# Transformer layer: rotary causal attention, layer norms, two-expert routed feed-forward

A Trainium2 kernel in raw Bass, and a series of changes to it. Each change is traced through the code, then its result is given.

The attention phase runs a list of steps in three sections: `before`, a loop body repeated `B - 1` times, and a tail. All engines walk the same list, and three PSUM slots rotate under the semaphores `filled` (slot written) and `left` (slot consumed). Inside it, the rotated queries and keys of the next batch are summed into `rope` and split into three parts in five steps shared by several engines. Those steps are counted by `split_chain`, five per table and ten per batch; the sync engine then stores `parts` to DRAM and loads them as operand stacks. A second phase runs the experts over the scattered token rows.

## The inputs

The reference program's inputs, by name, type and shape:

~~~text
L0_attn_x: float32 [4, 1024, 128]
L0_attn_Wq: float32 [128, 128]
L0_attn_Wk: float32 [128, 128]
L0_attn_Wv: float32 [128, 128]
L0_attn_Wo: float32 [128, 128]
L0_ffn_Wr: float32 [128, 8]
L0_ffn_W1: float32 [8, 128, 512]
L0_ffn_W2: float32 [8, 512, 128]
~~~

## The kernel

This version passes the check below. Parts that the changes do not touch are left out, as marked.

~~~python
from contextlib import ExitStack
import numpy as np
import concourse.bass as bass
from concourse import mybir
F32 = mybir.dt.float32
BF16 = mybir.dt.bfloat16
U32 = mybir.dt.uint32
ALU = mybir.AluOpType
ACT = mybir.ActivationFunctionType
AX = mybir.AxisListType
P = 128
D = 128
H = 16
DK = D // H
G = 4
NG = H // G
NEG = -3.0e38
EPS = 1e-5
SHIFT_AT = 96
SLOTS = 3
RING = 4
def score_items():
    out = []
    for half in range(2):
        for j in range(4 * half + 4):
            w = 512 - max(0, P * j - 512 * half)
            out += [(half, j, (0, 1, 2, 3))] if w <= 256 else [(half, j, (0, 1)), (half, j, (2, 3))]
    return out
def max_items():
    out = []
    for i in range(8):
        if i < 2:
            out.append((0, i, (0, 1, 2, 3)))
        elif i < 4:
            out += [(0, i, (0, 1)), (0, i, (2, 3))]
        else:
            out += [(1, i, (h,)) for h in range(G)]
    return out
E_ITEMS = score_items()
M_ITEMS = max_items()
NE, NM = len(E_ITEMS), len(M_ITEMS)
M_HALF = sum(1 for m in M_ITEMS if m[0] == 0)
E_HALF = sum(1 for e in E_ITEMS if e[0] == 0)
DIAGONAL = [j >= 4 * half for half, j, _ in E_ITEMS]
PV_GROUPS = sorted({(half, j) for half, j, _ in E_ITEMS})
PV_LAST = [max(n for n, e in enumerate(E_ITEMS) if e[:2] == g) for g in PV_GROUPS]
GROUP_OF = [PV_GROUPS.index(e[:2]) for e in E_ITEMS]
PV_PARTS = [1 if j == 0 else GROUP_OF.count(n) for n, (_, j) in enumerate(PV_GROUPS)]
NPV = len(PV_GROUPS)
IN_SLOT = ("E", "M", "MT", "N", "P", "AT", "O", "XT", "LG", "CT", "D")
LEAD = 7
M_FIXED = 120
LN_STEPS, CHOICE_STEPS, RANK_STEPS = 6, 24, 16
def maxima_of(db, g):
    items = [("M", db, g, m) for m in range(NM)]
    return items[:M_HALF + 3] + [("MT", db, g, 0)] + items[M_HALF + 3:]
def frame(db, g, maxima, extra, start=0, stop=NE, late=0):
    e_work = [0 if e < start + late else (512 - max(0, P * j - 512 * half)) * len(heads)
              for e, (half, j, heads) in enumerate(E_ITEMS[:stop])]
    m_work = [P * (M_ITEMS[m][1] + 1) * len(M_ITEMS[m][2]) + M_FIXED if kind == "M" else M_FIXED
              for kind, _, _, m in maxima]
    steps, n = [], 0
    for e in range(start, stop):
        share = sum(e_work[start:e + 1]) / sum(e_work[start:])
        while n < len(maxima) and sum(m_work[:n + 1]) <= share * sum(m_work) + 1:
            steps.append(maxima[n])
            n += 1
        steps.append(("E", db, g, e))
        steps += extra.get(e, [])
    return steps
def output_steps(db, g, first):
    before = {} if first else {2: [("C", *unit_before(db, g), 1)], 4: [("N", *unit_before(db, g), 1)]}
    if (db, g) == (1, 1):
        before[NE - 1] = [("MT", 1, 2, 1)]
    if not first and (db, g) != (0, 2):
        before[1] = [("MT", db, g, 1)]
    return {8: [("C", db, g, 0)], 10: [("N", db, g, 0)], **before}
def unit_before(db, g):
    return (db, g - 1) if g else (db - 1, NG - 1)
def merge(*plans):
    out = {}
    for plan in plans:
        for e, steps in plan.items():
            out[e] = out.get(e, []) + steps
    return out
def projection_plan():
    p = lambda *ms: [("P", 1, 0, m) for m in ms]
    split = lambda which, i: [("G", 1, which, i)]
    return {0: p(0), 1: p(1), 2: p(2), 4: split(0, 0), 5: p(3) + split(0, 1), 6: split(0, 2), 7: p(4) + split(0, 3),
            8: split(0, 4) + [("SQ", 1, 0, 0)], 9: split(1, 0), 10: split(1, 1), 11: split(1, 2) + p(5),
            12: split(1, 3), 13: split(1, 4) + [("SQ", 1, 0, 1), ("SK", 1, 0, 0)]}
def ending(db):
    one = lambda kind, m=0: (kind, db, 0, m)
    ln = [one("L", i) for i in range(LN_STEPS)]
    choice = [one("R", i) for i in range(CHOICE_STEPS)]
    rank = [one("K", i) for i in range(RANK_STEPS)]
    scatter = [one("S", t) for t in range(8)]
    frame0 = {5: [one("AT")], 7: [one("O")], 8: ln[0:3], 11: ln[3:5], 13: ln[5:6], 15: [one("XT")], 16: [one("LG")],
              17: choice[0:6], 18: choice[6:12], 19: choice[12:18]}
    frame1 = merge({0: choice[18:24], 2: [one("CT")], 17: [one("F")]},
                   {3 + i: rank[4 * i:4 * i + 4] for i in range(4)}, {7 + t: [scatter[t]] for t in range(8)})
    return frame0, frame1
def laid(*units):
    return [("V", 1, g, 0) for g in units]
def numbered(steps):
    out, n = [], 0
    steps = steps + [("D", 0, 0, i) for i in range(-sum(x[0] in IN_SLOT for x in steps) % SLOTS)]
    for step in steps:
        out.append((*step, n))
        n += step[0] in IN_SLOT
    return out, n
def units_2_3(last):
    if last:
        weights = {5: [("W2", 0, 0, 0)]}
        return frame(0, 2, maxima_of(0, 3), merge(output_steps(0, 2, False), weights)) + frame(0, 3, [], output_steps(0, 3, False))
    return (frame(0, 2, maxima_of(0, 3), merge(output_steps(0, 2, False), projection_plan()))
            + frame(0, 3, maxima_of(1, 0), merge(output_steps(0, 3, False), {
                0: [("SK", 1, 1, 0)], 6: laid(0), 7: laid(1), 8: laid(2), 10: [("SK", 1, 2, 0)]}), late=3))
def units_0_1():
    end0, end1 = ending(0)
    own = {6: [("SK", 1, 3, 0)], 8: laid(3)}
    return (frame(1, 0, maxima_of(1, 1), merge(output_steps(1, 0, False), end0, own))
            + frame(1, 1, maxima_of(1, 2), merge(output_steps(1, 1, False), end1)))
def steps_before():
    steps = [("P", 1, 0, m) for m in range(3)] + [("G", 1, 0, i) for i in range(5)] + [("SQ", 1, 0, 0)]
    steps += [("P", 1, 0, 3), ("P", 1, 0, 4)] + [("G", 1, 1, i) for i in range(5)] + [("SQ", 1, 0, 1)]
    steps += [("SK", 1, g, 0) for g in range(NG)] + [("P", 1, 0, 5)] + laid(*range(NG))
    first, second = maxima_of(1, 0), maxima_of(1, 1)
    extra = output_steps(1, 0, True)
    steps += first[:M_HALF + LEAD]
    steps += frame(1, 0, first[M_HALF + LEAD:], extra, stop=E_HALF)
    steps += second[:3] + [("MT", 1, 0, 1)] + second[3:LEAD]
    steps += frame(1, 0, second[LEAD:], extra, start=E_HALF)
    steps += frame(1, 1, maxima_of(1, 2), output_steps(1, 1, False))
    return numbered(steps)
def steps_of_batch(last):
    if not last:
        return numbered([("X", 1, 0, 0)] + units_2_3(False) + units_0_1())
    one = lambda kind, m=0: (kind, 0, 0, m)
    end = [("C", 0, NG - 1, 1), ("N", 0, NG - 1, 1), one("AT"), one("O")] + [one("L", i) for i in range(LN_STEPS)]
    end += [one("XT"), one("LG")] + [one("R", i) for i in range(CHOICE_STEPS)] + [one("CT")]
    end += [one("K", i) for i in range(RANK_STEPS)] + [one("S", t) for t in range(8)]
    return numbered(units_2_3(True) + end)
def build(nc, x, Wq, Wk, Wv, Wo, Wr, W1, W2, cos, sin, out):
    B, S, _ = x.shape
    E, _, F = W1.shape
    NT = S // P
    FC = F // P
    T = B * NT
    NTILES = 2 * T + E
    REGION = (T + 1) * P
    RT, RT_CNT = CHOICE_STEPS + RANK_STEPS, 17
    DW = D + 2
    SCALE = float(DK) ** -0.5
    assert S == 1024 and D == P and F == 512 and E == 8
    before, n_before = steps_before()
    body, n_body = steps_of_batch(False)
    tail, _ = steps_of_batch(True)
    assert n_before % SLOTS == 0 and n_body % SLOTS == 0
    ctx = ExitStack()
    with ctx:
        def sb(name, shape, dt=F32):
            return ctx.enter_context(nc.sbuf_tensor(name, shape, dt))
        def sem(name):
            return ctx.enter_context(nc.semaphore(name))
        slot = [ctx.enter_context(nc.psum_tensor(f"slot{i}", [P, 2, 512], F32)) for i in range(SLOTS)]
        opsum = [ctx.enter_context(nc.psum_tensor(f"opsum{i}", [P, 512], F32)) for i in range(2)]
# ... lines 168 to 185 left out
        x_rows = nc.dram_tensor("x_rows", ((E + 1) * REGION, DW), F32).ap()
        y_rows = nc.dram_tensor("y_rows", ((NTILES + E) * P, D), F32).ap()
        w2s = sb("w2s", [P, E, FC, D])
        attention = ctx.enter_context(ExitStack())
        def sb(name, shape, dt=F32):
            return attention.enter_context(nc.sbuf_tensor(name, shape, dt))
# ... lines 192 to 227 left out
        q_dram = nc.dram_tensor("q_dram", (B, H, 3, DK, S), BF16).ap()
        k_dram = nc.dram_tensor("k_dram", (B, H, 5, DK, S), BF16).ap()
# ... lines 230 to 239 left out
        vaug_done = sem("vaug_done")
        split_chain = sem("split_chain")
        parts_out = sem("parts_out")
        stack_in = [sem(f"stack_in{g}") for g in range(NG)]
        mparts_done = sem("mparts_done")
# ... lines 245 to 260 left out
        x1_kept = sem("x1_kept")
        x1_free = sem("x1_free")
        run_zero = sem("run_zero")
        x1_done = sem("x1_done")
# ... lines 265 to 275 left out
        N_TABLE = 17 + E
        N_CONSTS = 16 + 2 * NG
        phase = ctx.enter_context(ExitStack())
        block = phase.enter_context(nc.Block())
        def sections(eng, do):
            do(-1, before)
            with eng.Fori(0, B - 1) as b:
                do(b, body)
            do(B - 1, tail)
        def slot_of(b, n):
            if isinstance(b, int) and b < 0:
                return n % SLOTS, n // SLOTS
            return n % SLOTS, n_before // SLOTS + n // SLOTS + b * (n_body // SLOTS)
        def taken(eng, b, steps, kind, db, g, m):
            n = next(x[4] for x in steps if x[:4] == (kind, db, g, m))
            s, used = slot_of(b, n)
            eng.wait_ge(left[s], used + 1)
        def place(heads, h, w):
            return h % 2, (h // 2) * w if len(heads) == G else 0
        def width(half, j):
            return 512 - max(0, P * j - 512 * half)
        def tokens(b):
            return slice(NT * b, NT * b + NT) if isinstance(b, int) else bass.ds(b * NT, NT)
        def bc(s_):
            return s_.unsqueeze(2).to_broadcast([P, s_.shape[1], D])
        def norm_squares(pool, k, y, sq):
            pool.wait_ge(dve_chain, 4 * k + 3)
            nc.gpsimd.tensor_tensor(sq, y, y, ALU.mult).then_inc(ln_sq, 1)
        def norm_power(pool, k):
            pool.wait_ge(ln_var, k + 1)
            nc.gpsimd.tensor_tensor(stat[:, 3, :], stat[:, 0, :], neg_half[:, :], ALU.pow).then_inc(ln_pow, 1)
# ... lines 307 to 324 left out
        def split_step(eng, ops, bb, which, m):
            if m:
                eng.wait_ge(split_chain, 5 * (2 * bb + which) + m)
            if m == 0:
                ops.tensor_tensor(rope, tcos[:, :], tsin[:, :], ALU.add).then_inc(split_chain, 1)
            elif m == 2:
                ops.tensor_tensor(rest[:, :], rope, parts[:, which, 0, :], ALU.subtract).then_inc(split_chain, 1)
            else:
                ops.tensor_tensor(parts[:, which, 2, :], rest[:, :], parts[:, which, 1, :], ALU.subtract
                                  ).then_inc(split_chain, 1)
        @block.sync
        def _(sp):
# ... lines 337 to 343 left out
            def store_parts(bb, which):
                sp.wait_ge(split_chain, 5 * (2 * bb + which + 1))
                dram = (q_dram, k_dram)[which]
                for at in range(dram.shape[2]):
                    sp.dma_start(dram[bb, :, at], parts[:, which, at % 3, :]).then_inc(parts_out, 16)
            def load_stack(bb, g):
                sp.wait_ge(parts_out, 128 * bb + 128)
                heads = slice(G * g, G * g + G)
                for r in range(3):
                    rows = slice(3 * DK * r, 3 * DK * (r + 1))
                    q_src = q_dram[bb, heads].rearrange("h n d s -> (n d) h s")
                    for half in range(2):
                        sp.dma_start(stq[g][rows, half, :, :],
                                     q_src[:, :, 512 * half:512 * half + 512]).then_inc(stack_in[g], 16)
                    sp.dma_start(stk[g][rows, :, :],
                                 k_dram[bb, heads, r:r + 3].rearrange("h n d s -> (n d) h s")).then_inc(stack_in[g], 16)
            def shift_rows(u, g, half):
                sp.wait_ge(mparts_done, 2 * u + half + 1)
                for part in range(3):
                    sp.dma_start(stq[g][SHIFT_AT + part:SHIFT_AT + part + 1, half, :, :],
                                 mparts[:, half, part, :]).then_inc(mrow_in[half], 16)
# ... lines 365 to 368 left out
            def section(b, steps):
                for kind, db, g, m, n in steps:
                    if kind == "SQ":
                        store_parts(b + db, m)
                    if kind == "SK":
                        if steps is before:
                            sp.wait_ge(zeroed[g], 2)
                        else:
                            sp.wait_ge(pv_done, 1 + NPV * (NG * b + g + 1))
                        load_stack(b + db, g)
                    if kind == "MT":
                        shift_rows(NG * (b + db) + g, g, m)
                    if kind == "W2":
                        sp.wait_ge(pv_done, 1 + NPV * (NG * b + 2))
                        sp.dma_start(w2s[:, :, :, :], W2.rearrange("e (c p) h -> p e c h", p=P)).then_inc(w2_in, 16)
# ... lines 384 to 389 left out
        def _(pe):
# ... lines 391 to 393 left out
            def pv_group(b, steps, db, g, n, part):
# ... lines 395 to 398 left out
                if part == 0:
                    taken(pe, b, steps, "E", db, g, PV_LAST[n])
                if first == 0 and DIAGONAL[PV_LAST[n]]:
                    pe.wait_ge(masked, sum(DIAGONAL) * u + sum(DIAGONAL[:PV_LAST[n] + 1]))
# ... lines 403 to 414 left out
            def fill(b, steps, kind, db, g, m, n):
                s, used = slot_of(b, n)
                ps = slot[s]
                if not (steps is before and n < SLOTS):
                    pe.wait_ge(left[s], used)
                at = lambda t: ps[:, t // 4, P * (t % 4):P * (t % 4) + P]
                if kind == "P" and m == 0:
                    for t in range(NT):
                        src = xall[:, t, :] if steps is before else xnext[:, t, :]
                        if steps is not before and t == 0:
                            pe.wait_ge(xnext_done, b + 1)
                        mm = nc.tensor.transpose(at(t), src, ident[:, :])
                elif kind == "P":
                    if m == 1:
                        taken(pe, b, steps, "P", 1, 0, 0)
                        pe.wait_ge(w_in, 96)
                        pe.wait_ge(wrot, 4)
# ... lines 432 to 440 left out
                elif kind == "M":
                    half, i, heads = M_ITEMS[m]
                    if m == 0:
                        pe.wait_ge(stack_in[g], 16 * 9 * (b + db + 1))
                        if steps is before and g == 0:
                            pe.wait_ge(consts, N_CONSTS)
                    keys = P * (i + 1)
                    for h in heads:
                        for c in range(0, keys, 512):
# ... lines 450 to 452 left out
                            mm = nc.tensor.matmul(ps[:, bank, col:col + w], stq[g][0:SHIFT_AT, half, h, P * (i % 4):P * (i % 4) + P],
                                                  stk[g][0:SHIFT_AT, h, c:c + w], start=True, stop=not diag,
                                                  skip_group_check=True)
                            if diag:
                                mm = nc.tensor.matmul(ps[:, bank, col + w - P:col + w], identb[:, :], maskb[:, :],
                                                      start=False, stop=True, skip_group_check=True)
                elif kind == "MT":
                    taken(pe, b, steps, "M", db, g, NM - 1 if m else M_HALF - 1)
                    mm = nc.tensor.transpose(ps[0:16, 0, 0:P], negm[:, g % 2, m, :], ident[:, :])
                elif kind == "E":
# ... lines 463 to 475 left out
                elif kind == "AT":
                    taken(pe, b, steps, "N", 0, NG - 1, 1)
                    for t in range(NT):
                        mm = nc.tensor.transpose(at(t), attn[:, t, :], ident[:, :])
# ... lines 480 to 483 left out
                elif kind == "LG":
                    taken(pe, b, steps, "XT", 0, 0, 0)
                    pe.wait_ge(wr_in, 16)
                    for t in range(NT):
# ... lines 488 to 495 left out
                elif kind == "O":
                    taken(pe, b, steps, "AT", 0, 0, 0)
                    for t in range(NT):
                        mm = nc.tensor.matmul(at(t), attnT[:, P * t:P * t + P], wo[:, :], start=True, stop=True,
# ... lines 500 to 504 left out
            def section(b, steps):
                waiting = []
                for kind, db, g, m, n in steps:
                    if kind == "C":
                        while waiting and waiting[0] < (db, g, NPV if m else 4):
                            pv_group(b, steps, *waiting.pop(0))
                    if kind not in IN_SLOT:
                        continue
                    if kind == "E":
                        while waiting:
                            wdb, wg, group, part = waiting[0]
                            item = PV_LAST[group]
                            late = part == 1 or DIAGONAL[item] and PV_PARTS[group] == 1
                            if NE * (NG * (db - wdb) + g - wg) + m - item < 2 + late:
                                break
                            pv_group(b, steps, *waiting.pop(0))
                    fill(b, steps, kind, db, g, m, n)
                    if kind == "E":
                        if m in PV_LAST:
                            group = PV_LAST.index(m)
                            waiting += [(db, g, group, part) for part in range(PV_PARTS[group])]
                for group in waiting:
                    pv_group(b, steps, *group)
            sections(pe, section)
        @block.scalar
        def _(act):
            act.sem_inc(osb_done, 2)
            def section(b, steps):
                for kind, db, g, m, n in steps:
                    s, used = slot_of(b, n)
                    flat = slot[s][:, :, :].rearrange("p a c -> p (a c)")
                    if kind == "P" and m == 0:
                        act.wait_ge(filled[s], used + 1)
                        nc.scalar.activation(xT[:, :], flat, ACT.Copy).then_inc(left[s], 1)
                    if kind == "P" and m == 5:
                        act.wait_ge(filled[s], used + 1)
                        if steps is not before:
                            act.wait_ge(vaug_done, NG * (b + 1))
                        nc.scalar.activation(vraw[:, :, :].rearrange("p a c -> p (a c)"), flat,
                                             ACT.Copy).then_inc(left[s], 1)
                    if kind == "E":
                        half, j, heads = E_ITEMS[m]
                        if not (steps is before and g == 0 and m < RING):
                            e = m - RING
                            act.wait_ge(pv_done, 2 + NPV * (NG * (b + db) + g + e // NE) + GROUP_OF[e % NE])
                        act.wait_ge(filled[s], used + 1)
                        wide = width(half, j) * len(heads) // 2
                        nc.scalar.activation(probs[m % RING][:, :, 0:wide], slot[s][:, :, 0:wide], ACT.Exp,
                                             scale=SCALE).then_inc(left[s], 1)
                    if kind == "C":
                        act.wait_ge(pv_done, 1 + NPV * (NG * (b + db) + g) + (NPV if m else 4))
                        nc.scalar.activation(osb[:, m, :], opsum[m][:, :], ACT.Copy).then_inc(osb_done, 1)
                    if kind == "G" and m in (1, 3):
                        act.wait_ge(split_chain, 5 * (2 * (b + db) + g) + m)
                        nc.scalar.activation(parts[:, g, m // 2, :], rope if m == 1 else rest[:, :],
                                             ACT.Copy).then_inc(split_chain, 1)
                    if kind == "R" and m == 2:
                        act.wait_ge(rt_chain, RT * b + 2)
                        nc.scalar.activation(rt[1][:, :, :], rt[0][:, :, :], ACT.Exp).then_inc(rt_exp, 1)
                    if kind == "XT":
                        act.wait_ge(x1_done, b + 1)
                        nc.scalar.activation(x1[1][:, :, 0:D], x1[0][:, :, 0:D], ACT.Copy).then_inc(x1_twin, 1)
                    if kind in ("AT", "XT"):
                        act.wait_ge(filled[s], used + 1)
                        nc.scalar.activation(attnT[:, :], flat, ACT.Copy).then_inc(left[s], 1)
            sections(act, section)
        @block.vector
        def _(dve):
            two_ones = float(np.array([0x3F803F80], np.uint32).view(np.float32)[0])
            keys = [stk[g].rearrange("p h k -> p (h k)").bitcast(F32) for g in range(NG)]
            def stack_keys(g):
                nc.vector.memset(keys[g], 0.0).then_inc(keys_zeroed, 1)
                dve.wait_ge(keys_zeroed, g + 1)
                nc.vector.memset(keys[g][SHIFT_AT:SHIFT_AT + 3, :], two_ones).then_inc(zeroed[g], 1)
            stack_keys(0)
            dve.wait_ge(w_in, 96)
            for w, r in ((wq, wqr), (wk, wkr)):
                pair = w[:, :].rearrange("p (c two) -> p c two", two=2)
                rot = r[:, :].rearrange("p (c two) -> p c two", two=2)
                nc.vector.tensor_scalar(rot[:, :, 0], pair[:, :, 1], -1.0, None, ALU.mult).then_inc(wrot, 1)
                nc.vector.tensor_copy(rot[:, :, 1], pair[:, :, 0]).then_inc(wrot, 1)
            def section(b, steps):
                for kind, db, g, m, n in steps:
                    s, used = slot_of(b, n)
                    ps = slot[s]
                    flat = ps[:, :, :].rearrange("p a c -> p (a c)")
                    if kind == "P" and 1 <= m < 5:
                        dve.wait_ge(filled[s], used + 1)
                        if m in (1, 3) and not (steps is before and m == 1):
                            which = (m - 3) // 2
                            dve.wait_ge(split_chain, 5 * (2 * (b + db) + which) + 1)
                        if m % 2:
                            nc.vector.tensor_tensor(tcos[:, :], flat, cosT[:, :], ALU.mult).then_inc(left[s], 1)
                        else:
                            nc.vector.tensor_tensor(tsin[:, :], flat, sinT[:, :], ALU.mult).then_inc(left[s], 1)
                    if kind == "SQ" and steps is before and m == 1:
                        for unit in range(1, NG):
                            stack_keys(unit)
                    if kind == "G" and m % 2 == 0 and steps is before:
                        if m == 0:
                            taken(dve, b, steps, "P", 1, 0, 2 * g + 1)
                            taken(dve, b, steps, "P", 1, 0, 2 * g + 2)
                        split_step(dve, nc.vector, b + db, g, m)
                    if kind == "M":
                        half, i, heads = M_ITEMS[m]
                        dve.wait_ge(filled[s], used + 1)
                        keys = P * (i + 1)
                        out_ = negm[:, g % 2, half, :].rearrange("p (j a q) -> p a j q", a=2, j=2)
                        q = i % 4
                        if len(heads) == G:
                            src = ps[:, :, 0:2 * keys].rearrange("p a (j k) -> p a j k", j=2)
                            dst = out_[:, :, :, q]
                        elif len(heads) == 2:
                            src = ps[:, :, 0:keys]
                            dst = out_[:, :, heads[0] // 2, q]
                        else:
                            src = flat[:, 0:keys]
                            dst = out_[:, heads[0] % 2, heads[0] // 2, q:q + 1]
                        nc.vector.tensor_reduce(dst, src, AX.X, ALU.max, negate=True).then_inc(left[s], 1)
                    if kind == "MT":
                        dve.wait_ge(filled[s], used + 1)
                        if not (steps is before and g == 0):
                            dve.wait_ge(mparts_done, 2 * (NG * (b + db) + g - 1) + m + 1)
                        nc.vector.tensor_copy(mrow[:, m, :], ps[0:16, 0, 0:P]).then_inc(left[s], 1)
                    if kind == "N":
                        u = NG * (b + db) + g
                        dve.wait_ge(filled[s], used + 1)
                        view = ps[:, 0, :].rearrange("p (t h c) -> p t h c", t=4, h=G)
                        nc.vector.reciprocal(rsum[:, m, :, :], view[:, :, :, DK]).then_inc(dve_recip, 1)
                        dve.wait_ge(dve_recip, 2 * u + m + 1)
                        nc.vector.tensor_tensor(
# ... lines 636 to 642 left out
                    if kind == "L":
                        if m == 0:
                            taken(dve, b, steps, "O", 0, 0, 0)
                        layer_norm(dve, b, res, sq, m)
                        if m == LN_STEPS - 1:
                            dve.wait_ge(x1_free, b + 1)
                            nc.vector.tensor_tensor(x1[0][:, :, 0:D], res, bc(stat[:, 3, :]), ALU.mult).then_inc(x1_done, 1)
                    if kind == "LG":
# ... lines 651 to 653 left out
                    if kind == "R":
                        if m == 0:
                            taken(dve, b, steps, "LG", 0, 0, 0)
                        choose(b, m)
                        if m == 0:
                            dve.wait_ge(x1_done, b + 1)
                            settled()
                            nc.vector.tensor_copy(xall[:, tokens(b), :], x1[0][:, :, 0:D]).then_inc(x1_kept, 1)
                    if kind == "CT":
# ... lines 663 to 665 left out
                    if kind == "K":
                        if m == 0:
                            taken(dve, b, steps, "CT", 0, 0, 0)
                        rank(b, m)
                    if kind == "X":
                        dve.wait_ge(x_rest_in, 16)
                        dve.wait_ge(vaug_done, NG * (b + 1))
                        settled()
                        nc.vector.tensor_copy(xnext[:, :, :], xall[:, tokens(b + 1), :]).then_inc(xnext_done, 1)
                    if kind == "D":
                        dve.wait_ge(filled[s], used + 1)
                        dve.sem_inc(left[s], 1)
            def settled():
                dve.sem_inc(dve_settled, 1)
            def over_experts(s_):
                return s_.unsqueeze(2).to_broadcast([P, s_.shape[1], E])
            def over_tiles(s_):
                return s_.unsqueeze(1).to_broadcast([P, NT, E])
# ... lines 684 to 749 left out
                def step(ins):
                    done[0] += 1
                    ins.then_inc(table_done, 1)
                    dve.wait_ge(table_done, done[0])
# ... lines 754 to 790 left out
        def _(pool):
            pool.sem_inc(x1_free, 1)
            nc.gpsimd.memset(ident[:, :], 0.0).then_inc(ident_done, 1)
            pool.wait_ge(ident_done, 1)
# ... lines 795 to 823 left out
            nc.gpsimd.memset(tinfo[:, :, :], 0).then_inc(consts, 1)
            for g in range(NG):
                nc.gpsimd.memset(vaug[g][:, :, :, :], 0.0).then_inc(consts, 1)
            pool.wait_ge(consts, 16 + NG)
            for g in range(NG):
                nc.gpsimd.memset(vaug[g][:, :, :, DK:DK + 1], 1.0).then_inc(consts, 1)
            pool.wait_ge(consts, N_CONSTS)
            def settled():
                pool.sem_inc(pool_settled, 1)
            def lay_v(g):
                settled()
                nc.gpsimd.tensor_copy(vaug[g][:, :, :, 0:DK],
                                      vraw[:, :, G * DK * g:G * DK * (g + 1)].rearrange("p t (h c) -> p t h c", h=G)
                                      ).then_inc(vaug_done, 1)
            def split_max(u, first, m):
                if not first:
                    pool.wait_ge(mrow_in[m], 48 * u)
                k = 3 * (2 * u + m)
                a, r, p = mrow[:, m, :], mrest[:, m, :], mparts[:, m]
                settled()
                nc.gpsimd.tensor_copy(p[:, 0, :], a).then_inc(max_chain, 1)
                pool.wait_ge(max_chain, k + 1)
                nc.gpsimd.tensor_tensor(r, a, p[:, 0, :], ALU.subtract).then_inc(max_chain, 1)
                nc.gpsimd.tensor_tensor(p[:, 1, :], a, p[:, 0, :], ALU.subtract).then_inc(max_chain, 1)
                pool.wait_ge(max_chain, k + 3)
                nc.gpsimd.tensor_tensor(p[:, 2, :], r, p[:, 1, :], ALU.subtract).then_inc(mparts_done, 1)
            def section(b, steps):
                for kind, db, g, m, n in steps:
                    if kind == "G" and m % 2 == 0 and steps is not before:
                        if m == 0:
                            taken(pool, b, steps, "P", 1, 0, 2 * g + 2)
                            pool.wait_ge(parts_out, 128 * (b + db))
                        split_step(pool, nc.gpsimd, b + db, g, m)
                    if kind == "V":
                        if (steps is before or steps is body) and g == 0:
                            taken(pool, b, steps, "P", 1, 0, 5)
                        if steps is not before:
                            pool.wait_ge(pv_done, 1 + NPV * (NG * b + g + 1))
                        lay_v(g)
                    if kind == "MT":
                        taken(pool, b, steps, "MT", db, g, m)
                        split_max(NG * (b + db) + g, steps is before and g == 0, m)
                    if kind == "E" and DIAGONAL[m]:
                        half, j, heads = E_ITEMS[m]
                        taken(pool, b, steps, "E", db, g, m)
                        w = width(half, j)
                        if len(heads) == G:
                            v = probs[m % RING][:, :, 0:2 * w].rearrange("p a (j q) -> p a j q", j=2)[:, :, :, 0:P]
                            pattern = [[0, 2], [0, 2], [1, P]]
                        else:
                            v = probs[m % RING][:, :, 0:P]
                            pattern = [[0, 2], [1, P]]
                        settled()
                        nc.gpsimd.affine_select(out=v, in_=v, compare_op=ALU.is_ge, fill=0.0, base=0,
                                                pattern=pattern, channel_multiplier=-1).then_inc(masked, 1)
                    if kind == "L" and m == 3:
                        norm_squares(pool, b, res, sq)
                    if kind == "L" and m == 5:
                        norm_power(pool, b)
                    if kind == "S":
                        if m == 0:
                            pool.wait_ge(rt_chain, RT * b + RT)
                            settled()
                            pool.wait_ge(x1_twin, b + 1)
                            settled()
                        for k in range(2):
                            nc.gpsimd.indirect_dma_start(
                                x_rows, bass.IndirectOffsetOnAxis(ap=xr[:, k, m:m + 1], axis=0), x1[k][:, m, :], None
                            ).then_inc(scattered, 16)
                    if kind == "F":
                        pool.wait_ge(scattered, 16 * 2 * NT * (b + 1))
                        pool.sem_inc(x1_free, 1)
            sections(pool, section)
        phase.close()
        attention.close()
        experts = ctx.enter_context(ExitStack())
        def sb(name, shape, dt=F32):
            return experts.enter_context(nc.sbuf_tensor(name, shape, dt))
        XB, SB = 8, 4
# ... lines 903 to 930 left out
        def tile_loop(eng, step, last):
            assert NTILES % XB == 0 and XB % SB == 0
            for k in range(XB):
                step(k, k % XB, k // XB)
            with eng.Fori(1, NTILES // XB) as i:
                for u in range(XB):
                    step(XB * i + u, u, i)
            for k in range(NTILES, NTILES + last):
                step(k, k % XB, k // XB)
        def there(k):
            return not isinstance(k, int) or 0 <= k < NTILES
        def after_first(k, n):
            return not isinstance(k, int) or k >= n
        @block.sync
        def _(sp):
# ... lines 946 to 948 left out
            def step(k, u, r):
                row = sp.value_load(tinfo[0:1, 1, bass.ds(k, 1)], min_val=0, max_val=(E + 1) * REGION - P)
                if after_first(k, XB):
                    sp.wait_ge(y_stored[u % SB], 16 * (XB // SB * (r - 1) + u // SB + 1))
                sp.dma_start(xin[u][:, :], x_rows[bass.ds(row, P), :]).then_inc(tile_in[u], 16)
# ... lines 954 to 968 left out
            def expert(k):
                return pe.value_load(tinfo[0:1, 0, bass.ds(k, 1)], min_val=0, max_val=E - 1)
            def turn_x(k, u, r):
                pe.wait_ge(tile_in[u], 16 * (r + 1))
                if after_first(k, 2):
                    pe.wait_ge(xT_out, k - 1)
                nc.tensor.transpose(x_ps[u % 2], xin[u][:, 0:D], ident[:, :]).then_inc(x_turned, 1)
            def first(k, u):
                pe.wait_ge(xT_out, k + 1)
                pe.wait_ge(w1_there, k + 1)
                if after_first(k, SB):
                    pe.wait_ge(hid_out, k - SB + 1)
                for c in range(FC):
                    mm = nc.tensor.matmul(hid_ps[u % SB][:, P * c:P * c + P], w1e[u % SB][:, P * c:P * c + P],
                                          xinT[u % SB][:, :], start=True, stop=True, skip_group_check=True)
                mm.then_inc(hid_made, 1)
            def second(k, u):
                e = expert(k)
                pe.wait_ge(hid_out, k + 1)
                if after_first(k, 2):
                    pe.wait_ge(y_out, k - 1)
                for c in range(FC):
                    mm = nc.tensor.matmul(y_ps[u % 2], hid[u % SB][:, P * c:P * c + P], w2s[:, bass.ds(e, 1), c, :],
                                          start=(c == 0), stop=(c == FC - 1))
                mm.then_inc(y_made, 1)
            def step(k, u, r):
                if there(k):
                    turn_x(k, u, r)
                if there(k - 1):
                    first(k - 1, (u - 1) % XB)
                if there(k - 2):
                    second(k - 2, (u - 2) % XB)
            tile_loop(pe, step, 2)
        @block.scalar
        def _(act):
            act.wait_ge(we_in, 16)
            def step(k, u, r):
                if there(k):
                    e = act.value_load(tinfo[0:1, 0, bass.ds(k, 1)], min_val=0, max_val=E - 1)
                    if after_first(k, SB):
                        act.wait_ge(hid_made, k - SB + 1)
                        act.sem_inc(act_settled, 1)
                    nc.scalar.activation(w1e[u % SB][:, :], w1s[:, bass.ds(e, 1), :].rearrange("p e f -> p (e f)"),
                                         ACT.Copy).then_inc(w1_there, 1)
                if there(k - 2):
                    act.wait_ge(hid_made, k - 1)
                    nc.scalar.activation(hid[(u - 2) % SB][:, :], hid_ps[(u - 2) % SB], ACT.Relu).then_inc(hid_out, 1)
            tile_loop(act, step, 2)
            for b in range(B):
                act.wait_ge(mixed, 4 * b + 4)
                nc.scalar.activation(yk[b][:, 0], yk[b][:, 1], ACT.Square).then_inc(squared, 1)
        @block.vector
        def _(dve):
            def step(k, u, r):
                if there(k):
                    dve.wait_ge(x_turned, k + 1)
                    nc.vector.tensor_copy(xinT[u % SB][:, :], x_ps[u % 2]).then_inc(xT_out, 1)
                if there(k - 2):
                    v = (u - 2) % XB
                    dve.wait_ge(y_made, k - 1)
                    if after_first(k - 2, SB):
                        stored = XB // SB * (r - (u < 2)) + v // SB
                        dve.wait_ge(y_stored[v % SB], 16 * stored)
                    nc.vector.tensor_scalar(y[v % SB][:, :], y_ps[v % 2], xin[v][:, D + 1:D + 2], None, ALU.mult
                                            ).then_inc(y_out, 1)
# ... lines 1034 to 1058 left out
            def step(k, u, r):
                pool.wait_ge(y_out, k + 1)
                pool.sem_inc(pool_settled, 1)
                nc.gpsimd.indirect_dma_start(
                    y_rows, bass.IndirectOffsetOnAxis(ap=xin[u][:, D:D + 1].bitcast(U32), axis=0), y[u % SB][:, :], None
                ).then_inc(y_stored[u % SB], 16)
            tile_loop(pool, step, 0)
            def power(b):
                pool.wait_ge(ln_var, B + b + 1)
                nc.gpsimd.tensor_tensor(stats[:, b, 3, :], stats[:, b, 0, :], neg_half[:, :], ALU.pow
                                        ).then_inc(ln_pow, 1)
# ... lines 1070 to 1077 left out
def rope_tables(S):
    inv = (1.0 / 10000.0 ** (np.arange(0, DK, 2, dtype=np.float32) / np.float32(DK))).astype(np.float32)
    angles = np.outer(np.arange(S, dtype=np.float32), inv).astype(np.float32)
    lay = lambda t: np.ascontiguousarray(np.tile(np.repeat(t.astype(np.float32), 2, axis=-1).T, (H, 1)))
    return lay(np.cos(angles)), lay(np.sin(angles))
_INS = ["L0_attn_x", "L0_attn_Wq", "L0_attn_Wk", "L0_attn_Wv", "L0_attn_Wo", "L0_ffn_Wr", "L0_ffn_W1", "L0_ffn_W2"]
def kernel(**inputs):
# ... lines 1085 to 1087 left out
    B, S, _ = inputs["L0_attn_x"].shape
# ... lines 1089 to 1091 left out
    for name, a in given.items():
        arrays[f"in_{name}_dram"] = a
        args.append(nc.dram_tensor(f"in_{name}_dram", a.shape, mybir.dt.from_np(a.dtype), kind="ExternalInput").ap())
    out = nc.dram_tensor("out_0_dram", (B, S, D), F32, kind="ExternalOutput").ap()
# ... lines 1096 to 1099 left out
~~~

## The check

Each version is built for the chip and then run in the instruction-level simulator with its race detector on. The run must end, and the outputs must be finite and agree with the reference within bounds. A version can fail by a data race (a PSUM bank conflict among them), a semaphore race, a deadlock, NaN or inf, wrong values, a read of memory that it has not written, or a refusal by the build. The simulator fills memory that was never written with NaN and refuses most reads of bytes that still belong to an earlier tile.

## Change 1, to the kernel above

~~~diff
--- before.py
+++ after.py
@@ -48,7 +48,7 @@
 PV_PARTS = [1 if j == 0 else GROUP_OF.count(n) for n, (_, j) in enumerate(PV_GROUPS)]
 NPV = len(PV_GROUPS)
 IN_SLOT = ("E", "M", "MT", "N", "P", "AT", "O", "XT", "LG", "CT", "D")
-LEAD = 7
+LEAD, LATE = 7, 6
 M_FIXED = 120
 LN_STEPS, CHOICE_STEPS, RANK_STEPS = 6, 24, 16
 def maxima_of(db, g):
@@ -86,9 +86,9 @@
 def projection_plan():
     p = lambda *ms: [("P", 1, 0, m) for m in ms]
     split = lambda which, i: [("G", 1, which, i)]
-    return {0: p(0), 1: p(1), 2: p(2), 4: split(0, 0), 5: p(3) + split(0, 1), 6: split(0, 2), 7: p(4) + split(0, 3),
-            8: split(0, 4) + [("SQ", 1, 0, 0)], 9: split(1, 0), 10: split(1, 1), 11: split(1, 2) + p(5),
-            12: split(1, 3), 13: split(1, 4) + [("SQ", 1, 0, 1), ("SK", 1, 0, 0)]}
+    return {0: p(0), 1: p(1), 2: p(2), 3: split(0, 0), 4: split(0, 1), 5: split(0, 2), 7: split(0, 3) + p(3),
+            8: split(0, 4) + [("SQ", 1, 0, 0)] + p(4), 10: split(1, 0), 11: split(1, 1) + p(5), 12: split(1, 2),
+            13: split(1, 3), 14: split(1, 4) + [("SQ", 1, 0, 1), ("SK", 1, 0, 0)]}
 def ending(db):
     one = lambda kind, m=0: (kind, db, 0, m)
     ln = [one("L", i) for i in range(LN_STEPS)]
@@ -555,6 +555,8 @@
                         act.wait_ge(pv_done, 1 + NPV * (NG * (b + db) + g) + (NPV if m else 4))
                         nc.scalar.activation(osb[:, m, :], opsum[m][:, :], ACT.Copy).then_inc(osb_done, 1)
                     if kind == "G" and m in (1, 3):
+                        if m == 1 and steps is not before:
+                            act.wait_ge(parts_out, 128 * (b + db))
                         act.wait_ge(split_chain, 5 * (2 * (b + db) + g) + m)
                         nc.scalar.activation(parts[:, g, m // 2, :], rope if m == 1 else rest[:, :],
                                              ACT.Copy).then_inc(split_chain, 1)
@@ -600,10 +602,15 @@
                     if kind == "SQ" and steps is before and m == 1:
                         for unit in range(1, NG):
                             stack_keys(unit)
-                    if kind == "G" and m % 2 == 0 and steps is before:
+                    if kind == "G" and (m == 0 or m % 2 == 0 and steps is before):
                         if m == 0:
+                            if steps is not before:
+                                dve.wait_ge(x1_free, b + 1)
                             taken(dve, b, steps, "P", 1, 0, 2 * g + 1)
+                            settled()
                             taken(dve, b, steps, "P", 1, 0, 2 * g + 2)
+                            if g == 1 and steps is not before:
+                                dve.wait_ge(split_chain, 5 * (2 * (b + db) + 1))
                         split_step(dve, nc.vector, b + db, g, m)
                     if kind == "M":
                         half, i, heads = M_ITEMS[m]
@@ -849,10 +856,7 @@
                 nc.gpsimd.tensor_tensor(p[:, 2, :], r, p[:, 1, :], ALU.subtract).then_inc(mparts_done, 1)
             def section(b, steps):
                 for kind, db, g, m, n in steps:
-                    if kind == "G" and m % 2 == 0 and steps is not before:
-                        if m == 0:
-                            taken(pool, b, steps, "P", 1, 0, 2 * g + 2)
-                            pool.wait_ge(parts_out, 128 * (b + db))
+                    if kind == "G" and m in (2, 4) and steps is not before:
                         split_step(pool, nc.gpsimd, b + db, g, m)
                     if kind == "V":
                         if (steps is before or steps is body) and g == 0:
~~~

Split step 0 outside `before` moves from `pool` to the vector engine with new waits, the `parts_out` wait moves to the scalar engine, and `projection_plan` is respaced. Two things are to be checked: whether every reader of `rope` for the first table finishes before the second table's sum overwrites it, and whether the previous batch's stores have read `parts` before any engine rewrites it.

The first table's `rope` is read by the scalar engine in step 1 and by `pool` in step 2. The vector engine issues step 0 and `pool` keeps only `m in (2, 4)`, so a table has five increments. Each step from 1 to 4 waits for `5 * (2 * bb + which) + m`, which makes the five serial. In body 0 the count starts at 10, and the second sum waits for `5 * (2 * (b + db) + 1)`, 15. Both readers are complete by then.

`parts` is written in steps 1 and 3 by the scalar engine and in step 4 by `pool`. The previous batch stores it with three DMAs to `q_dram` and five to `k_dram`, 16 each, 128 in all. Step 1 waits for `128 * (b + db)`, 128 in body 0, and steps 3 and 4 follow step 1 through `split_chain`. The new batch's first store waits for 15 on `split_chain`, so it cannot supply any of the 128. Every old store has finished before `parts` is rewritten.

Verdict: it passes the check.

Result: the version passed the check.

## Change 2, to the kernel above

~~~diff
--- before.py
+++ after.py
@@ -600,8 +600,10 @@
                     if kind == "SQ" and steps is before and m == 1:
                         for unit in range(1, NG):
                             stack_keys(unit)
-                    if kind == "G" and m % 2 == 0 and steps is before:
+                    if kind == "G" and (m == 0 or m % 2 == 0 and steps is before):
                         if m == 0:
+                            if steps is not before:
+                                dve.wait_ge(x1_free, b + 1)
                             taken(dve, b, steps, "P", 1, 0, 2 * g + 1)
                             taken(dve, b, steps, "P", 1, 0, 2 * g + 2)
                         split_step(dve, nc.vector, b + db, g, m)
~~~

The vector engine now also issues split step 0 outside `before`, after waiting on `x1_free` and on both projection results. Two things are to be checked: whether each `split_chain` threshold still stands for the completion of the step it names, and whether each write of `rope` is ordered against every other access to it.

In `before` a table's five steps give five increments, so the count is 10 when body 0 begins. There the vector engine issues step 0, and `pool` still issues 0, 2 and 4 under `m % 2 == 0 and steps is not before`. With steps 1 and 3 on the scalar engine that is six. Two sums bring the count to 12, the value `split_step` awaits before step 2, while step 1 may not have written `parts[:, which, 0, :]`. The thresholds no longer name their steps.

Both sums write `rope`. The vector engine's waits on `x1_free` and on `left` for the two products. The one on `pool` waits on `left` for the `tsin` product, then on `parts_out` for 128, which the stores of batch 0 supply. For `m == 0` `split_step` has no `split_chain` wait. Nothing `pool` awaits is raised by the vector sum, so neither write is ordered after the other.

The data race on `rope` is met before the shifted thresholds, because the surplus increment fires only when the second of these writes completes.

Verdict: it fails with a data race.

Result: the version failed with a data race.

~~~text
RaceCondition: Single-core race (core 0)
WRITE(wide_rope) without proper synchronization with prior op WRITE(wide_rope) which is DVE instruction #112, but this WRITE is only synchronized with DVE instructions through #108.
Prior Instruction I-4390 : DVE TensorTensor wait:S[left2]>=R[DVE_tmp_4361] out=[dt.float32@wide_rope_set:[[1040, 128], [1, 1024]]] in=[dt.float32@tcos_set:[[1024, 128], [1, 1024]], dt.float32@tsin_set:[[1024, 128], [1, 1024]]] op=AluOpType.add  update:S[split_chain]++1
Current Instruction I-5419 :  PL TensorTensor wait:S[parts_out]>=R[Pool_tmp_5416] out=[dt.float32@wide_rope_set:[[1040, 128], [1, 1024]]] in=[dt.float32@tcos_set:[[1024, 128], [1, 1024]], dt.float32@tsin_set:[[1024, 128], [1, 1024]]] op=AluOpType.add  update:S[split_chain]++1
~~~

## Change 3, on top of change 1

~~~diff
--- before.py
+++ after.py
@@ -115,7 +115,7 @@
         return frame(0, 2, maxima_of(0, 3), merge(output_steps(0, 2, False), weights)) + frame(0, 3, [], output_steps(0, 3, False))
     return (frame(0, 2, maxima_of(0, 3), merge(output_steps(0, 2, False), projection_plan()))
             + frame(0, 3, maxima_of(1, 0), merge(output_steps(0, 3, False), {
-                0: [("SK", 1, 1, 0)], 6: laid(0), 7: laid(1), 8: laid(2), 10: [("SK", 1, 2, 0)]}), late=3))
+                0: [("SK", 1, 1, 0)], 6: laid(0), 7: laid(1), 8: laid(2), 10: [("SK", 1, 2, 0)]}), late=LATE))
 def units_0_1():
     end0, end1 = ending(0)
     own = {6: [("SK", 1, 3, 0)], 8: laid(3)}
@@ -555,8 +555,6 @@
                         act.wait_ge(pv_done, 1 + NPV * (NG * (b + db) + g) + (NPV if m else 4))
                         nc.scalar.activation(osb[:, m, :], opsum[m][:, :], ACT.Copy).then_inc(osb_done, 1)
                     if kind == "G" and m in (1, 3):
-                        if m == 1 and steps is not before:
-                            act.wait_ge(parts_out, 128 * (b + db))
                         act.wait_ge(split_chain, 5 * (2 * (b + db) + g) + m)
                         nc.scalar.activation(parts[:, g, m // 2, :], rope if m == 1 else rest[:, :],
                                              ACT.Copy).then_inc(split_chain, 1)
~~~

The frame of unit (0, 3) now takes `late=LATE`, which is 6, instead of 3, and the scalar engine's `parts_out` wait before split step 1 is removed. Two things are to be checked: whether the remaining waits order the previous batch's stores from `parts` before the activation that rewrites it, and whether the shifted maxima leave no cyclic wait over `left` and `filled`.

In a body, step 1 waits for the increment of the vector engine's step 0. In the section before, that engine reduced the `M` steps of unit (1, 2), each behind `dve.wait_ge(filled[s], used + 1)`. `fill` begins that unit behind `pe.wait_ge(stack_in[g], 16 * 9 * (b + db + 1))`. The nine loads counted there were issued behind `sp.wait_ge(parts_out, 128 * bb + 128)`, which is all eight stores of 16. The path runs from stores through loads, matmul, reduction and sum to the activation, so the old stores have read `parts`.

With `late=LATE` the first six score items weigh 0. A maximum weighs at least `M_FIXED`, 120, against a limit of 1, so none precedes item 5. At item 19 `share` is 1, and all 22 `M` steps and the `MT` are placed. `numbered` counts slots in the new order, and every engine walks that list. `fill` waits on `left` for the slot's earlier use, three slot steps back, and a consumer waits on `filled` for its own step. These waits point backwards, so no circle closes.

Verdict: it passes the check.

Result: the version passed the check.

## Change 4, on top of change 3

~~~diff
--- before.py
+++ after.py
@@ -555,6 +555,8 @@
                         act.wait_ge(pv_done, 1 + NPV * (NG * (b + db) + g) + (NPV if m else 4))
                         nc.scalar.activation(osb[:, m, :], opsum[m][:, :], ACT.Copy).then_inc(osb_done, 1)
                     if kind == "G" and m in (1, 3):
+                        if m == 1 and steps is not before:
+                            act.wait_ge(parts_out, 128 * (b + db))
                         act.wait_ge(split_chain, 5 * (2 * (b + db) + g) + m)
                         nc.scalar.activation(parts[:, g, m // 2, :], rope if m == 1 else rest[:, :],
                                              ACT.Copy).then_inc(split_chain, 1)
~~~

The scalar engine again waits for `parts_out` to reach `128 * (b + db)` before split step 1 outside `before`. Two things are to be checked: whether that count is reached without any work the scalar engine issues later, and whether it covers every store of the previous batch that reads `parts` before the activation rewrites it.

In body 0, `128 * (b + db)` is 128. The stores behind it are the two `SQ` steps of `before`, which wait for 5 and 10 on `split_chain`. Those counts need steps 1 and 3 of both tables of batch 0, which the scalar engine issued in `before`, ahead of this wait. In body b the threshold is 128 times b + 1, and the last stores belong to the `SQ` steps of the section before, again fed by activations ahead in the same queue. The count needs nothing the scalar engine issues later.

Each batch stores three blocks to `q_dram` and five to `k_dram`, reading `parts[:, which, at % 3, :]`. Eight stores of 16 make 128, so the threshold takes in every store of batches 0 to b. A store of the new batch cannot fill in for one of them: `store_parts` waits for all five split steps of its table, and step 1 of the first table is behind this wait. Steps 3 and 4 follow step 1 through `split_chain`, so all rewriting of `parts` comes after the old stores.

Verdict: it passes the check.

Result: the version passed the check.

## Change 5, on top of change 3

~~~diff
--- before.py
+++ after.py
@@ -86,9 +86,9 @@
 def projection_plan():
     p = lambda *ms: [("P", 1, 0, m) for m in ms]
     split = lambda which, i: [("G", 1, which, i)]
-    return {0: p(0), 1: p(1), 2: p(2), 3: split(0, 0), 4: split(0, 1), 5: split(0, 2), 7: split(0, 3) + p(3),
-            8: split(0, 4) + [("SQ", 1, 0, 0)] + p(4), 10: split(1, 0), 11: split(1, 1) + p(5), 12: split(1, 2),
-            13: split(1, 3), 14: split(1, 4) + [("SQ", 1, 0, 1), ("SK", 1, 0, 0)]}
+    return {0: p(0), 1: p(1), 2: p(2), 4: split(0, 0), 5: p(3) + split(0, 1), 6: split(0, 2), 7: p(4) + split(0, 3),
+            8: split(0, 4) + [("SQ", 1, 0, 0)], 9: split(1, 0), 10: split(1, 1), 11: split(1, 2) + p(5),
+            12: split(1, 3), 13: split(1, 4) + [("SQ", 1, 0, 1), ("SK", 1, 0, 0)]}
 def ending(db):
     one = lambda kind, m=0: (kind, db, 0, m)
     ln = [one("L", i) for i in range(LN_STEPS)]
@@ -555,6 +555,8 @@
                         act.wait_ge(pv_done, 1 + NPV * (NG * (b + db) + g) + (NPV if m else 4))
                         nc.scalar.activation(osb[:, m, :], opsum[m][:, :], ACT.Copy).then_inc(osb_done, 1)
                     if kind == "G" and m in (1, 3):
+                        if m == 1 and steps is not before:
+                            act.wait_ge(parts_out, 128 * (b + db))
                         act.wait_ge(split_chain, 5 * (2 * (b + db) + g) + m)
                         nc.scalar.activation(parts[:, g, m // 2, :], rope if m == 1 else rest[:, :],
                                              ACT.Copy).then_inc(split_chain, 1)
~~~

The earlier spacing of `projection_plan` returns, with split step 0 still on the vector engine, and the scalar engine again waits on `parts_out` before split step 1. Two things are to be checked: whether the vector engine's `split_chain` wait before the second table depends on no step queued behind it, and whether `tcos` and `tsin` are overwritten only after the first table's sum has read them.

The second sum stands after score item 9 and waits for 15 in body 0, where the count starts at 10. Its five sources stand earlier in the list: step 0 on the vector engine after item 4, step 1 on the scalar engine after 5, step 2 on `pool` after 6, step 3 on the scalar engine after 7 and step 4 on `pool` after 8. Step 1 also needs 128 on `parts_out`, which the eight stores of `before` supply. `fill` waits on `left` for a slot's earlier use and, through `taken`, for earlier steps of the list, so the items ahead of these steps need nothing queued behind the vector engine's wait.

`tcos` is rewritten by projection 3 after item 5 and `tsin` by projection 4 after item 7. For `m` equal to 3, `which` is 0, and the vector engine waits for `5 * (2 * (b + db) + which) + 1`, 11. Only the first sum can lift the count from 10 to 11, since step 1 itself waits for 11. That sum is ahead in the same queue. Projection 4 follows the same wait, so both products are read before they are replaced.

Verdict: it passes the check.

Result: the version passed the check.

## Change 6, on top of change 1

~~~diff
--- before.py
+++ after.py
@@ -115,7 +115,7 @@
         return frame(0, 2, maxima_of(0, 3), merge(output_steps(0, 2, False), weights)) + frame(0, 3, [], output_steps(0, 3, False))
     return (frame(0, 2, maxima_of(0, 3), merge(output_steps(0, 2, False), projection_plan()))
             + frame(0, 3, maxima_of(1, 0), merge(output_steps(0, 3, False), {
-                0: [("SK", 1, 1, 0)], 6: laid(0), 7: laid(1), 8: laid(2), 10: [("SK", 1, 2, 0)]}), late=3))
+                0: [("SK", 1, 1, 0)], 6: laid(0), 7: laid(1), 8: laid(2), 10: [("SK", 1, 2, 0)]}), late=LATE))
 def units_0_1():
     end0, end1 = ending(0)
     own = {6: [("SK", 1, 3, 0)], 8: laid(3)}
@@ -610,7 +610,7 @@
                             settled()
                             taken(dve, b, steps, "P", 1, 0, 2 * g + 2)
                             if g == 1 and steps is not before:
-                                dve.wait_ge(split_chain, 5 * (2 * (b + db) + 1))
+                                dve.wait_ge(split_chain, 5 * 2 * (b + db) + 3)
                         split_step(dve, nc.vector, b + db, g, m)
                     if kind == "M":
                         half, i, heads = M_ITEMS[m]
~~~

The frame of unit (0, 3) takes `late=LATE`, and the vector engine's wait before the second table's sum drops from five `split_chain` increments of the first table to three. Two things are to be checked: whether all readers of `rope` are done at the third increment, and whether the sum's own increment cannot satisfy a `split_chain` wait meant for the first table's steps 3 and 4.

In body 0 the count starts at 10. Step 0 makes 11, the scalar engine's step 1 reads `rope` and makes 12, and step 2 on `pool` reads `rope` and makes 13. Steps 1 and 2 wait for 11 and 12, so at `5 * 2 * (b + db) + 3`, 13, both readers are done. Overwriting `rope` there harms none of them.

Two increments of the first table are still due: step 3 on the scalar engine and step 4 on `pool`, which waits for 14 and writes `parts[:, which, 2, :]`. The sync engine's `store_parts` waits for `5 * (2 * bb + which + 1)`, 15, to store that table. The second sum waits on `x1_free`, on `left` for its products and on 13; none of these needs step 4.

Take the count at 14, with step 4 still subtracting. The vector engine finishes its sum, and its `split_chain` increment makes 15. The sync engine's wait passes, and its DMA reads a third part that `pool` has not finished. The wait for 15 no longer stands for step 4, a semaphore race.

Verdict: it fails with a semaphore race.

Result: the version failed with a semaphore race.

~~~text
SemaphoreRace: DVE (I-4455) increments semaphore 118:split_chain from 15 to 16 and is not ordered after SP (I-7942)'s wait for it >= 15, which can be met by Pool (I-5465) (incremented it to 15) and also by this update: on hardware the wait may pass after either.
~~~
